# A change to a kernel

A Trainium2 kernel in raw Bass. Each change is traced through the code before it is run; then its result is given, and at the end why.

## The inputs

From the reference program:

~~~python
kernel_name = 'mk_hybrid_d1_jaxref_r8_3c020f'
~~~

The reference program's inputs, by name, type and shape:

~~~text
L0_attn_a_hidden_states: float32 [4, 512, 128]
L0_attn_a_rms1_w: float32 [128]
L0_attn_a_rms2_w: float32 [128]
L0_attn_a_in_proj_w: float32 [128, 512]
L0_attn_a_conv_w: float32 [256, 1, 4]
L0_attn_a_conv_b: float32 [256]
L0_attn_a_x_proj_w: float32 [256, 96]
L0_attn_a_dt_proj_w: float32 [64, 256]
L0_attn_a_dt_proj_b: float32 [256]
L0_attn_a_A_log: float32 [256, 16]
L0_attn_a_D_skip: float32 [256]
L0_attn_a_out_proj_w: float32 [256, 128]
L0_attn_a_router_w: float32 [128, 8]
L0_attn_a_Wg: float32 [8, 128, 512]
L0_attn_a_Wu: float32 [8, 128, 512]
L0_attn_a_Wd: float32 [8, 512, 128]
L0_attn_b_W_dq: float32 [64, 128]
L0_attn_b_W_uq: float32 [128, 64]
L0_attn_b_W_dkv: float32 [64, 128]
L0_attn_b_W_uk: float32 [128, 64]
L0_attn_b_W_uv: float32 [128, 64]
L0_attn_b_W_o: float32 [128, 128]
L0_ffn_w_gate: int32 [384, 128]
L0_ffn_w_up: int32 [384, 128]
L0_ffn_w_down: int32 [128, 384]
~~~

## The kernel

This version passes the check below. Parts that the changes do not touch are left out, as marked.

~~~python
from contextlib import ExitStack
import concourse.bass as bass
from concourse import mybir
F32 = mybir.dt.float32
BF16 = mybir.dt.bfloat16
F32R = mybir.dt.float32r
I32 = mybir.dt.int32
U32 = mybir.dt.uint32
ALU = mybir.AluOpType
ACT = mybir.ActivationFunctionType
AX = mybir.AxisListType.X
P = 128
# ... lines 13 to 16 left out
        self.eng, self.sem, self.n = eng, sem, 0
# ... lines 18 to 21 left out
def build(nc, x_in, rms1_w, rms2_w, in_proj_w, conv_w, conv_b, x_proj_w, dt_proj_w, dt_proj_b,
          A_log, D_skip, out_proj_w, router_w, Wg, Wu, Wd, W_dq, W_uq, W_dkv, W_uk, W_uv, W_o,
          w_gate, w_up, w_down, out):
    NB, L, D = x_in.shape
    NT = NB * L // P
    TB = L // P
    DI = in_proj_w.shape[1] // 2
    CT = DI // P
    NS = A_log.shape[1]
    DC = conv_w.shape[2]
    RK = dt_proj_w.shape[0]
    NE, _, FF = Wg.shape
# ... lines 34 to 39 left out
    HB = 2
    HL = HB * L
    QS = float(HS) ** -0.5
    DQ = 1.0 / 127.0
# ... lines 44 to 47 left out
    with ctx:
        def sb(name, shape, dt=F32):
            return ctx.enter_context(nc.sbuf_tensor(name, shape, dt))
        def sem(name):
            return ctx.enter_context(nc.semaphore(name))
        ps = ctx.enter_context(nc.psum_tensor("ps", [P, 8, 512], F32))
        def bank(k, n=1):
            return ps[:, k, :] if n == 1 else ps[:, k:k + n, :]
# ... lines 56 to 68 left out
        ident = sb("ident", [P, P])
# ... lines 70 to 99 left out
        at = [0]
        def carve(shape, dt=F32):
            n = 1
            for s in shape:
                n *= s
            words = n if dt != BF16 else n // 2
            a = arena[:, at[0]:at[0] + words]
            at[0] += words
            assert at[0] <= ARENA, at[0]
            if dt != F32:
                a = a.bitcast(dt)
            names = " ".join(f"a{i}" for i in range(len(shape)))
            if len(shape) == 1:
                return a
            return a.rearrange(f"p ({names}) -> p {names}", **{f"a{i}": s for i, s in enumerate(shape)})
        ipw = carve([2 * DI])
        xpw = carve([CT, RK + 2 * NS])
        dtw = carve([DI])
        opw = carve([CT, D])
        convw = carve([CT, DC])
        convb = carve([CT])
        dtb = carve([CT])
        dsk = carve([CT])
        at[0] += -at[0] % 16
        aneg = carve([CT, NS])
        convd = carve([DC, P])
# ... lines 126 to 132 stand in the diff
        xc = carve([CT, HL])
# ... lines 134 to 140 stand in the diff
        v_to = at[0]
        at[0] = scan_from
        RING, STATES, SUMS, BS = 3, 3, 4, 3
        hst = carve([STATES, CT, L])
        at[0] += 2
        hC = carve([SUMS, CT, L])
        at[0] = max(at[0], v_to)
        wint = carve([3, HID], I32)
        wflt = carve([3, HID])
        adq, auq, adkv, auk, auv, ao = (carve([P]) for _ in range(6))
        auqT, aoT, aqqT, akT, av = (carve([P]) for _ in range(5))
# ... lines 152 to 158 stand in the diff
        YR = 4
        CH = (0, 3, 8, 13, 18, NBLK)
        EARLY = 2
        tri = carve([P], BF16)
# ... lines 163 to 167 left out
        ridf = ps[:, 4, 64:64 + 2 * TH].rearrange("p (k t) -> p k t", k=2)
        req = (ps[:, 4, 128:128 + TH * NE].rearrange("p (t e) -> p t e", t=TH), carve([TH, NE]))
# ... lines 170 to 177 left out
        at[0] = ARENA - 3 * NE * FF
        xip = carve([HB, CT, L + 4])
        dts = carve([HB, L])
        at[0] = ARENA - 3 * NE * FF
# ... lines 182 to 192 left out
        at[0] = 0
# ... lines 194 to 210 left out
        at[0] = 11 * 1024 - SPARE
# ... lines 212 to 215 left out
        at[0] = HIDDEN_AT
# ... lines 217 to 220 left out
        mrow = carve([2, L], BF16)
# ... lines 222 to 226 left out
        at[0] = moe_from
# ... lines 228 to 230 left out
        at[0] = rows_at
        xg0 = carve([NBLK, NROW])
        assert rows_at + CH[EARLY] * NROW <= moe_from + CT * HL
        at[0] = rows_at + (2 * 3 * L) // 2 + 2 * L + L
# ... lines 235 to 246 left out
        bc_rows = nc.dram_tensor("bc_rows", [NB, 2 * NS, L], F32).ap()
# ... lines 248 to 266 left out
        s_ip = sem("in_proj_done")
        s_xi = sem("xi_ready")
# ... lines 269 to 275 left out
        s_dts = sem("dt_ready")
# ... lines 277 to 287 left out
        s_cs = [sem(f"c_row_spread{k}") for k in range(CS)]
        s_bs = [sem(f"b_row_spread{k}") for k in range(BS)]
        s_da = sem("dA_ready")
        s_dbx = sem("dBx_ready")
        s_scan = sem("scan_done")
        s_hc = sem("hC_ready")
# ... lines 294 to 299 stand in the diff
        s_h2 = sem("h2_ready")
        s_tr2 = sem("h2_transposed")
        s_h2T = sem("h2T_ready")
# ... lines 303 to 311 left out
        s_sl = sem("slots_ready")
        s_eb = sem("block_experts_ready")
        s_sc = [sem(f"rows_scattered{h}") for h in range(2)]
        s_xg = [[sem(f"block_rows_loaded{h}_{q}") for q in range(len(CH) - 1)] for h in range(2)]
# ... lines 316 to 349 left out
        s_vv = sem("v_ready")
        s_s1 = sem("scores_q_major")
        s_mx = sem("row_max_ready")
# ... lines 353 to 359 stand in the diff
        s_ot = sem("o_copied")
        s_ott = sem("o_transposed")
        s_yn = sem("attn_divided")
        s_ya = sem("attn_added")
        block = ctx.enter_context(nc.Block())
        def wait(eng, s, n):
            if not isinstance(n, int) or n > 0:
                eng.wait_ge(s, n)
# ... lines 368 to 379 left out
            return slice(2 * TB * h, 2 * TB * h + 2 * TB)
        DT = (2, 4, 4, 4)
        X_BANK = (4, 0, 4, 4)
# ... lines 383 to 392 stand in the diff
                sums.append(g - SUM_LAG)
            if g in on_dve:
                sums.append(g)
# ... lines 396 to 401 stand in the diff
            return len([d for d in on_dve if d <= g])
        def mamba_in(h, c):
            return h2T[:, HB + c, :] if h else xT[:, c, :]
        loads = [(w1c[:, :], rms1_w.rearrange("(p o) -> p o", o=1)),
                 (w2c[:, :], rms2_w.rearrange("(p o) -> p o", o=1)),
                 (ipw[:, :], in_proj_w), (dtw[0:RK, :], dt_proj_w), (rw[:, :], router_w),
# ... lines 408 to 426 left out
        prep += [(turn(QL), auq[:, 0:QL], ident[:], True, auqT[0:QL, :], 0),
                 (turn(P), ao[:, :], ident[:], True, aoT[:, :], 0),
# ... lines 429 to 434 left out
        NPREP = len(prep)
        PREP_AT = [2, 4, 6, 52, 54, 56]
        first_1 = NS * HB
# ... lines 438 to 450 stand in the diff
        NORM_AT = (first_1 + 6, first_1 + 7)
# ... lines 452 to 457 stand in the diff
        PAIRS, UNITS, LAG = NH // 2, (NH // 4) * TB, 2
        HP = PAIRS // 2
        uses = {"qk": "qk_rest", "o_turn": "o_add", "f_turn": "f_low"}
# ... lines 461 to 466 left out
        steps, later, use = [], [], []
        for a in range(NB * PAIRS + HP + LAG):
# ... lines 469 to 508 left out
        last = NB - 1
# ... lines 510 to 527 left out
        before = [("o_turn", last, 0), ("o_turn", last, 1)] + left
# ... lines 529 to 543 left out
        def _(sp):
            for b in range(NB):
                sp.dma_start(x[:, tiles(b), :], xd[b]).then_inc(s_x[b], 16)
            sp.wait_ge(s_w, 16 * len(loads))
# ... lines 548 to 553 left out
            ):
                sp.dma_start(dst, src).then_inc(s_aw, 16)
            sp.dma_start(wde[:, :, :].rearrange("p e (t d) -> p e t d", t=FT),
                         Wd.rearrange("e (t p) d -> p e t d", p=P)).then_inc(s_wg, 16)
            sp.wait_ge(s_zr, 1)
            for h in range(2):
                sp.dma_start(moe_rows[h].rearrange("(p q) d -> p q d", p=P),
                             blank).then_inc(s_zf, 16)
            def expert_weights(m):
                if m == 0:
                    sp.wait_ge(s_ip, 4 * HB + 10)
# ... lines 565 to 570 stand in the diff
                b, n = divmod(g, NS)
# ... lines 572 to 584 stand in the diff
            STORE_AT = {0: 0, BS: 1, 28: 2, first_1 + 2: 3}
            for g in range(NST):
                if g in STORE_AT:
                    store_rows(STORE_AT[g])
                if g % NS == 0:
                    sp.wait_ge(s_bt, 16 * (g // NS + 1))
# ... lines 591 to 593 left out
                m = g - NS * HB - 4
                if 0 <= m < 2 * NE:
                    expert_weights(m)
            spread_c(NST - 2)
            spread_c(NST - 1)
            def load_blocks(h):
# ... lines 600 to 606 stand in the diff
                    sp.dma_start(xg[h][:, CH[q]:CH[q + 1], :],
                                 moe_rows[h][CH[q] * P:CH[q + 1] * P, :].rearrange("(b p) d -> p b d", p=P)
                                 ).then_inc(s_xg[h][q], 16)
            def load_outputs(b):
                h, c = divmod(b, HB)
                for k in range(YR):
                    sp.wait_ge(s_yst[k], 16 * len([i for i in range(NBLK * (h + 1)) if i % YR == k]))
                sp.dma_start(got[b], moe_out[h][2 * c * L:2 * (c + 1) * L, :].rearrange(
# ... lines 615 to 617 left out
            def place_ones(b):
                sp.wait_ge(s_rows, 1)
                sp.wait_ge(s_kz, b + 1)
                for r in range(2):
                    sp.dma_start(kz[64 * r + QR:64 * r + QR + 24:8, kslot(b), r, :, :],
                                 onesr[0:3, :].unsqueeze(1).to_broadcast([3, PAIRS, L])).then_inc(s_ones[b], 16)
            def place_zeros(b):
                if b == 2:
                    sp.wait_ge(s_fu, tile_number(0, NB - 1, HT - 1) + 1)
# ... lines 627 to 630 left out
            def place(b, w, parts):
                g = kslot(b) if w else b % SL
                for n, part in enumerate(((0, 0, 1, 0, 2, 1, 1), (0, 1, 0, 2, 0, 1, 2))[w]):
                    if part in parts and w == 0:
                        sp.dma_start(qq[n:P:8, g, :, :], qp[:, w, part, :]).then_inc(s_qk[b][w], 16)
# ... lines 636 to 639 left out
            def place_first(b, w):
                if b >= SL:
                    sp.wait_ge(s_s2, 2 * UNITS * (b - SL + 1))
# ... lines 643 to 646 left out
                sp.wait_ge(s_qh, 2 * b + w + 1)
                place(b, w, (0,))
            def place_rest(b, w):
                sp.wait_ge(s_qp, 2 * (2 * b + w) + 2)
# ... lines 651 to 661 left out
            for b in range(NB):
                sp.wait_ge(s_fa, NB + b + 1)
                sp.dma_start(od[b], x[:, tiles(b), :]).then_inc(s_out, 16)
            sp.wait_ge(s_out, 16 * NB)
        @block.gpsimd
        def _(pool):
# ... lines 668 to 721 left out
            def scatter(h, t, k):
                pool.wait_ge(s_sl, h + 1)
# ... lines 724 to 732 left out
            def form_dx(b):
                cs = slice(b % HB * L, b % HB * L + L)
                pool.wait_ge(s_dl, b + 1)
                G.tensor_tensor(dx[:, :, cs], delta[:, :, cs], xc[:, :, cs], ALU.mult).then_inc(s_dx, 1)
            DX_AT = {NS - 4: 1, 2 * NS - 1: 2, 3 * NS - 4: 3}
            for b in range(NB):
                cs = slice(b % HB * L, b % HB * L + L)
                pool.wait_ge(s_dx, b + 1)
                for n in range(NS):
                    g = state_of(b, n)
# ... lines 743 to 745 left out
                    wait(pool, s_scan, CT * (g - RING + 1))
                    G.tensor_tensor(dBx[:, g % RING, :, :], dx[:, :, cs],
                                    bs[:, g % BS, :].unsqueeze(1).to_broadcast([P, CT, L]),
# ... lines 749 to 760 stand in the diff
                    if g == ROUTE_AT["power"]:
                        mean_powers(0)
                    j = g - SCATTER_FROM
                    if j >= 0:
                        scatter(0, j // 2, j % 2)
            for j in range(NST - SCATTER_FROM, 2 * TH):
# ... lines 767 to 790 left out
            def split_max(b, q):
                k, n = b % 2, 2 * b + q
                pool.wait_ge(s_mx, (2 * b + q + 1) * HP * TURNS)
                wait(pool, s_mt, n - 3)
# ... lines 795 to 821 left out
        def _(act):
# ... lines 823 to 829 left out
            def mamba_input(h, c, k):
                act.wait_ge(s_tr, HB * h + c + 1)
                S.activation(mamba_in(h, c), bank(k), ACT.Copy, scale=w1c[:, 0:1]).then_inc(s_xT, 1)
            for c in range(HB):
                mamba_input(0, c, c)
            def moe_input(b):
                act.wait_ge(s_tr2, b + 1)
                S.activation(h2T[:, b, :], bank((4, 5, 7, 7)[b]), ACT.Copy, scale=w2c[:, 0:1]).then_inc(s_h2T, 1)
            def prep_copies(q):
                act.wait_ge(s_wp, PREPS[q].stop)
                for n, (src, _, _, _, dst, _) in list(enumerate(prep))[PREPS[q]]:
                    if n in (NPREP - 2, NPREP - 6):
                        S.activation(dst.rearrange("p (r d j) -> p j r d", r=2, d=HS),
                                     src.rearrange("p (j r d) -> p j r d", r=2, d=HS), ACT.Copy,
                                     scale=QS if n == NPREP - 2 else 1.0).then_inc(s_wpc, 1)
                    else:
                        S.copy(dst, src).then_inc(s_wpc, 1)
            def logits(h):
                act.wait_ge(s_rt, h + 1)
                S.copy(wtok[:, tiles_of(h), :],
                       ps[:, (4, 7)[h], 0:2 * TB * NE].rearrange("p (t e) -> p t e", e=NE)).then_inc(s_rx, 1)
# ... lines 851 to 859 left out
            def squares(h):
                for c in range(HB):
                    act.wait_ge(s_r, HB * h + c + 1)
# ... lines 863 to 866 left out
            def row_copy(b):
                act.wait_ge(s_pj, b + 1)
                S.copy(dts[0:RK + 2 * NS, b % HB, :], ps[0:RK + 2 * NS, X_BANK[b], :]).then_inc(s_dts, 1)
            def relu_abs(c, e):
# ... lines 871 to 874 left out
                else:
                    S.activation(delta[:, e, L:HL], bank(DT[c] + e), ACT.Relu, bias=dtb[:, e:e + 1]).then_inc(s_dtr, 1)
# ... lines 877 to 892 left out
            def inputs_0():
                for c in range(HB):
                    banks = ((2, 3, 4, 5), (6, 7, 0, 1))[c]
                    for e in range(CT):
                        act.wait_ge(s_ip, 4 * c + e + 1)
                        S.copy(xip[:, c, e, 4:4 + L], bank(banks[e])).then_inc(s_xi, 1)
                    for e in range(CT):
                        act.wait_ge(s_ip, 4 * c + 2 + e + 1)
# ... lines 901 to 917 left out
            def silu_z(e, c, src):
                S.activation(zr[:, e, c * L:c * L + L], src, ACT.Silu).then_inc(s_zs, 1)
            def silus_1():
                act.wait_ge(s_xi, 2 * HB + 8)
# ... lines 922 to 924 left out
                act.wait_ge(s_ip, 4 * HB + 10)
                for e in range(CT):
                    silu_conv(e, 1, bank(5 - e))
                for e in range(CT):
# ... lines 929 to 948 stand in the diff
                    act.wait_ge(s_dx, c + 1)
                    S.copy(xc[:, e, cs], bank(5)).then_inc(s_xi, 1)
                elif what == "silu":
                    silus_1()
                elif what == "rows":
                    row_copy(HB + c)
                elif what == "relu":
# ... lines 956 to 958 left out
                    S.activation(zr[:, e, L:HL], bank(DT[HB + c] + e), ACT.Relu, bias=dtb[:, e:e + 1]).then_inc(s_dtr, 1)
                    if e == CT - 1:
                        ch.link(last)
                elif what == "exp":
                    ch.link(S.activation(xT[:, :, :], xT[:, :, :], ACT.Exp, scale=-1.0))
                elif what == "log":
# ... lines 965 to 973 stand in the diff
                wait(act, s_scan, CT * (g - 1) + e + 1)
                S.activation(bank(6 + e), delta[:, e, c * L:c * L + L], ACT.Exp,
                             scale=aneg[:, e, n:n + 1]).then_inc(s_da, 1)
            for g in range(NST):
# ... lines 978 to 986 stand in the diff
                    squares(0)
                if g in NORM_AT:
                    norm_h2(g - NORM_AT[0])
                if g - 2 in PREP_AT:
                    prep_copies(PREP_AT.index(g - 2))
                if g in COPY_AT:
                    copy_ahead(*COPY_AT[g])
                if g == ROUTE_AT["input"]:
                    moe_input(0)
                    moe_input(1)
                if g == ROUTE_AT["logits"]:
# ... lines 998 to 1002 left out
            def clear_keys(b):
                S.copy(kz[:, kslot(b), :, :, :].rearrange("p r j l -> p (r j l)").bitcast(F32).rearrange(
                    "p (n l) -> p n l", l=L // 2),
                       zeror[:, :].bitcast(F32).unsqueeze(1).to_broadcast([P, 2 * PAIRS, L // 2])).then_inc(s_kz, 1)
# ... lines 1007 to 1010 left out
            def turn(b):
                act.wait_ge(s_at, b + 1)
                wait(act, s_av, b)
                S.copy(xA[:, 0:L], bank(7)).then_inc(s_axT, 1)
            def first_part(b, w):
# ... lines 1016 to 1018 left out
                S.copy(qp[:, w, 0, :], bank(7)).then_inc(s_qh, 1)
            def vals(b):
                act.wait_ge(s_av, b + 1)
                act.wait_ge(s_vpad, b + 1)
                S.copy(vv[:, b, :, :, 0:HS], bank(7).rearrange("p (t h d) -> p t h d", t=TB, d=HS)).then_inc(s_vv, 1)
            def place_max(b, q):
# ... lines 1025 to 1036 stand in the diff
                    wait(act, s_pv, c - 2)
                    if c == 2:
                        act.wait_ge(s_xr, NB)
                act.wait_ge(s_s2, 2 * c + q + 1)
                S.activation(pts[c % 3][:, 2 * q:2 * q + 2, kt * P:L], ps[:, 2 * q:2 * q + 2, kt * P:L],
                             ACT.Exp).then_inc(s_ex, 1)
            def outputs(c):
                if c % TB == TB - 1:
                    b, n = c // UNITS, c // TB
                    act.wait_ge(s_pv, c + 1)
                    wait(act, s_ott, b * TB)
                    S.copy(ot[:, n % 4, :], bank(6)).then_inc(s_ot, 1)
            def f_turn(p, b):
                act.wait_ge(s_ft, p * NB + b + 1)
                S.copy(ffn_input(p, b)[0], bank(7)).then_inc(s_fxT, 1)
            parts = dict(f_turn=f_turn, turn=turn, qk=first_part, vals=vals, place_max=place_max, scores=exps, values=outputs,
                         h2turn=lambda c: moe_input(HB + c), route=lambda: logits(1), top_a=lambda: router_exp(1))
            def tile_silu(n):
                act.wait_ge(s_fg, n + 1)
                wait(act, s_fh, n - 1)
                S.activation(fsg[:, n % 2, :], bank(n % 2), ACT.Silu, scale=DQ).then_inc(s_fs, 1)
# ... lines 1058 to 1062 left out
            def block_input(i):
# ... lines 1064 to 1066 left out
                S.activation(xh[:, i % 2, :], ps[:, 5, 0:P], ACT.Copy,
                             scale=w2c[:, 0:1]).then_inc(s_xh, 1)
            def block_weights(i):
# ... lines 1070 to 1073 left out
                if i == 0:
                    act.wait_ge(s_hc, len(on_dve))
                    act.wait_ge(s_hp, len(on_pool))
# ... lines 1077 to 1085 left out
            for m, what in enumerate(items):
                act.wait_ge(s_g, m + 1)
                wait(act, s_hm, m - 1)
                S.activation(sg[:, m % 2, :], bank(m % 2), ACT.Silu,
                             scale=1.0 if what[0] == "block" else DQ).then_inc(s_sg, 1)
# ... lines 1091 to 1107 left out
        def _(dve):
# ... lines 1109 to 1127 left out
            def norm_start(h):
# ... lines 1129 to 1134 left out
                V.tensor_scalar(small[:, 1, sl], mv[:, sl, 1], 1.0 + EPS, EPS * EPS, ALU.mult, ALU.add).then_inc(s_var, 1)
# ... lines 1136 to 1168 left out
            def top_b(h):
                sl = tiles_of(h)
                dve.wait_ge(s_re, h + 1)
                wait(dve, s_rk, h)
# ... lines 1173 to 1189 left out
            def find_slots(h, ranks):
# ... lines 1191 to 1208 left out
                V.tensor_copy(slotu[:, h, :, :], slotf[:, :, :]).then_inc(s_sl, 1)
            def rank_bank(h):
                return ps[:, (5, 7)[h], 0:(TH + 1) * NE].rearrange("p (t e) -> p t e", e=NE)
            def conv_1(b, acc, turn):
                V.tensor_scalar(acc, xip[:, b % HB, 1, 1:1 + L], convw[:, 1, 0:1], None, ALU.mult).then_inc(s_cc, 1)
                for k in range(1, DC):
                    dve.wait_ge(s_cc, (DC - 1) * turn + k)
                    V.scalar_tensor_tensor(acc, xip[:, b % HB, 1, 1 + k:1 + k + L], convw[:, 1, k:k + 1], acc,
                                           ALU.mult, ALU.add).then_inc(s_cd if k == DC - 1 else s_cc, 1)
            def first_conv(b):
                dve.wait_ge(s_xi, 2 * b + 2)
# ... lines 1220 to 1228 left out
            def form_delta(b):
# ... lines 1230 to 1237 left out
                else:
                    V.tensor_tensor(delta[:, :, cs], zr[:, :, L:HL], xT[:, :, :], ALU.add).then_inc(s_dl, 1)
            def add_residual(h):
                for c in range(HB):
                    b = HB * h + c
                    dve.wait_ge(s_op, b + 1)
                    V.tensor_tensor(r[:, tiles(b), :], bank(OUT_BANK[b]).rearrange("p (j d) -> p j d", j=TB),
                                    r[:, tiles(b), :], ALU.add).then_inc(s_r, 1)
            def residual_moments(h):
                dve.wait_ge(s_r, HB * h + HB)
# ... lines 1248 to 1253 left out
            def h2_norm(h, asked):
                dve.wait_ge(s_rstd, asked)
                dve.wait_ge(s_sc[0], 16 * 2 * TH)
                for c in range(HB):
                    for j in range(TB):
                        t = TB * (HB * h + c) + j
                        last = V.tensor_scalar(nb[:, c, j, :], r[:, t, :], small[:, 2, t:t + 1], None, ALU.mult)
# ... lines 1261 to 1263 left out
            V.tensor_tensor(dx[:, :, 0:L], delta[:, :, 0:L], xc[:, :, 0:L], ALU.mult).then_inc(s_dx, 1)
            def scan(g, e):
                dve.wait_ge(s_da, CT * g + e + 1)
                if e == 0:
                    dve.wait_ge(s_dbx, g + 1)
# ... lines 1269 to 1280 stand in the diff
                dve.wait_ge(s_scan, CT * g + CT)
                wait(dve, s_ys, k - SUMS + 1)
# ... lines 1283 to 1291 stand in the diff
                V.tensor_tensor(zs[:, :, cs], bank(0, 2), (zs, zr)[h][:, :, cs], ALU.mult).then_inc(s_yg, 1)
            for g in range(NST):
                b, n = divmod(g, NS)
# ... lines 1295 to 1373 left out
            def rest_part(b, w):
                dve.wait_ge(s_qh, 2 * b + w + 1)
                wait(dve, s_qp, 2 * (2 * b + w - 2) + 2)
                V.tensor_tensor(qr[:, w, :], bank(7), qp[:, w, 0, :], ALU.subtract).then_inc(s_qr, 1)
            def maxima(b, j, n):
# ... lines 1379 to 1382 left out
                wait(dve, s_mx, m - 1)
# ... lines 1384 to 1390 left out
            def finish(b, qt):
# ... lines 1392 to 1396 left out
                wait(dve, s_ya, n - TB)
                V.tensor_tensor(yn[:, qt, :].rearrange("p (h d) -> p h d", d=HS), o[:, :, 0:HS],
                                rs[:, qt, :].unsqueeze(2).to_broadcast([P, NH, HS]), ALU.mult).then_inc(s_yn, 1)
# ... lines 1400 to 1424 left out
            for m, what in enumerate(items):
                dve.wait_ge(s_sg, m + 1)
                dve.wait_ge(s_u2, m + 1)
                if what[0] == "block":
                    i = what[1]
                    wait(dve, s_dn, i - 1)
                    V.tensor_tensor(hs[:, i % 2, :], sg[:, m % 2, :], bank(2 + m % 2), ALU.mult).then_inc(s_hm, 1)
# ... lines 1432 to 1434 left out
                else:
                    b, f = what[1:]
                    wait(dve, s_fd, b)
                    V.tensor_tensor(fh0[:, f, :], sg[:, m % 2, :], bank(2 + m % 2), ALU.mult).then_inc(s_hm, 1)
# ... lines 1439 to 1449 left out
        def _(pe):
            T = nc.tensor
            def mm(o, l, rr, start=True, stop=True):
                return T.matmul(o, l, rr, start=start, stop=stop)
# ... lines 1454 to 1461 left out
            def prepare(q):
                pe.wait_ge(s_wflt, 1)
                pe.wait_ge(s_aw, 16 * 9)
                wait(pe, s_wpc, PREPS[q].start)
                for o, l, rr, turned, _, _ in prep[PREPS[q]]:
                    (T.transpose(o, l, rr) if turned else mm(o, l, rr)).then_inc(s_wp, 1)
# ... lines 1468 to 1472 left out
            def router(h):
                pe.wait_ge(s_h2T, HB * h + HB)
# ... lines 1475 to 1479 left out
            def rank(h):
# ... lines 1481 to 1488 left out
            def x_proj(h, c):
# ... lines 1490 to 1494 left out
            def dt_proj(h, c):
                pe.wait_ge(s_dts, HB * h + c + 1)
                for e in range(CT):
                    mm(bank(DT[HB * h + c] + e), dtw[0:RK, e * P:e * P + P], dts[0:RK, c, :]).then_inc(s_dtp, 1)
            def out_proj(h, behind=None):
# ... lines 1500 to 1512 left out
            def inputs_0():
                for c in range(HB):
                    pe.wait_ge(s_xT, c + 1)
                    banks = ((2, 3, 4, 5), (6, 7, 0, 1))[c]
                    for m in range(4):
                        mm(bank(banks[m]), ipw[:, m * P:m * P + P], mamba_in(0, c)).then_inc(s_ip, 1)
                pe.wait_ge(s_dconst, 1)
                for c in range(HB):
                    pe.wait_ge(s_xi, 2 * c + 2)
                    taps(bank((2, 6)[c]), c, range(DC)).then_inc(s_cv, 1)
# ... lines 1523 to 1532 left out
            def taps_1(o, c, some):
                for k in some:
                    last = mm(o, convd1[:, k, :], xip[:, c, 1, 1 + k:1 + k + L], start=(k == 0), stop=(k == DC - 1))
                return last
            def ahead(what, c, e):
                if what == "xi":
                    pe.wait_ge(s_dtr, CT)
                    if (c, e) == (1, 1):
                        pe.wait_ge(s_wpc, PREPS[2].stop)
                    else:
                        wait(pe, s_xi, 4 + 2 * c + e if c or e else 0)
                    mm(bank(XI_BANK[c][e]), ipw[:, e * P:e * P + P], mamba_in(1, c)).then_inc(s_ip, 1)
# ... lines 1545 to 1554 stand in the diff
                        pe.wait_ge(s_xi, 4 + (5, 8)[c])
                        taps_1(bank(5 - c), c, (0, 1))
                    else:
                        taps_1(bank(5 - c), c, (2, 3)).then_inc(s_ip, 1)
                elif what == "taps":
                    if e == 0:
                        pe.wait_ge(s_xi, 4 + (3, 7)[c])
                        taps(bank(5), c, (0, 1))
                    else:
                        taps(bank(5), c, (2, 3)).then_inc(s_ip, 1)
# ... lines 1565 to 1575 left out
            def skip(b):
                c = b % HB
                for e in range(CT):
                    mm(bank(e), dskd[:, e, :], xc[:, e, c * L:c * L + L], stop=False)
            def ysum(g):
                if g in on_pool:
                    pe.wait_ge(s_hp, pool_count(g))
                else:
                    pe.wait_ge(s_hc, dve_count(g))
                src = hC[:, slot(g), :, :]
# ... lines 1586 to 1591 stand in the diff
                if g in on_dve:
                    ysum(g)
            inputs_0()
            skip(0)
            for g in range(NST):
                if g:
                    b, n = divmod(g - 1, NS)
# ... lines 1599 to 1605 stand in the diff
                    if g >= first_1:
                        pe.wait_ge(s_sl, 1)
                    prepare(q)
                if g in AHEAD:
                    ahead(*AHEAD[g])
                if g == ROUTE_AT["h2turn"]:
                    pe.wait_ge(s_dl, NB)
                    pe.wait_ge(s_r, HB)
# ... lines 1614 to 1620 left out
            def block_turn(i):
# ... lines 1622 to 1625 left out
                wait(pe, s_xh, i)
                if i == 0:
                    pe.wait_ge(s_zs, 2 * NB)
                T.transpose(ps[:, 5, 0:P], xg[h][:, k, 0:D], ident[:]).then_inc(s_xt, 1)
            out_proj(1, block_turn)
            def turn_last(c):
                pe.wait_ge(s_r, NB)
                wait(pe, s_h2T, HB + c)
# ... lines 1634 to 1637 left out
            def gate_up(i):
# ... lines 1639 to 1641 left out
                wait(pe, s_sg, m - 1)
# ... lines 1643 to 1646 left out
                wait(pe, s_hm, m - 1)
# ... lines 1648 to 1651 left out
            def down(i, e):
                pe.wait_ge(s_hm, item("block", i) + 1)
                wait(pe, s_yb, i)
# ... lines 1655 to 1670 left out
            def qk(b, w):
                bank7((s_qh, s_qr), (2 * b + w + 1,) * 2)
                pe.wait_ge(s_axT, b + 1)
                mm(bank(7), (wqq, mT)[w][:], xA[:, 0:L]).then_inc(s_aq, 1)
# ... lines 1675 to 1679 left out
            def maxima(b, j, n):
# ... lines 1681 to 1687 left out
                wait(pe, s_mx, m - 1)
# ... lines 1689 to 1693 left out
            def place_max(b, q):
# ... lines 1695 to 1697 left out
                for qt in range(TB):
                    last = T.transpose(max_rows[:, qt * P:qt * P + P],
                                       m3[:, b % 2, q, qt, :, :, :].rearrange("p r c j -> p (r c j)"), identb[:])
                last.then_inc(s_mt, 1)
            def scores(c, q):
                b, u, kt = c // UNITS, c // TB % 4, c % TB
# ... lines 1704 to 1710 stand in the diff
                       qq[:, b % SL, 2 * u + q, kt * P:L], stop=False)
                for r in range(2):
                    last = mm(ps[:, 2 * q + r, kt * P:kt * P + P], identb[:], kmask[:], start=False)
                last.then_inc(s_s2, 1)
            def values(c):
# ... lines 1716 to 1719 left out
                if kt == 0:
                    wait(pe, s_ot, c // TB)
# ... lines 1722 to 1747 left out
            def moe_tile(b, f):
                m = item("tile", b, f)
                pe.wait_ge(s_fxl, b + 1)
                wait(pe, s_sg, m - 1)
                two_parts(bank(m % 2), wgT, f, 0, b).then_inc(s_g, 1)
                wait(pe, s_hm, m - 1)
                two_parts(bank(2 + m % 2), wuT, f, 0, b).then_inc(s_u2, 1)
            def ffn_tile(p, b, f):
                n = tile_number(p, b, f)
                pe.wait_ge(s_fxl, p * NB + b + 1)
                wait(pe, s_fh, n - 1)
                two_parts(bank(n % 2), wgT, f, p, b).then_inc(s_fg, 1)
                two_parts(bank(2 + n % 2), wuT, f, p, b).then_inc(s_fu, 1)
            def ffn_down(p, b):
# ... lines 1762 to 1766 left out
                else:
                    pe.wait_ge(s_fh, tile_number(p, b, HT - 1) + 1)
                    wait(pe, s_fa, q - 1 if p else b)
# ... lines 1770 to 1826 left out
~~~

## The check

Each version is built for the chip and then run in the instruction-level simulator with its race detector on. The run must end, and the outputs must be finite and agree with the reference within bounds. A version can fail by a data race, a semaphore race, a deadlock, NaN or inf, wrong values, a read of memory that it has not written, or a refusal by the build. The simulator fills memory that was never written with NaN and refuses most reads of bytes that still belong to an earlier tile.

## Change 1, to the kernel above

~~~diff
--- before.py
+++ after.py
@@ -126,7 +126,8 @@
         dskd = carve([CT, P])
         CS = 3
         cs_rows = carve([CS, L])
-        at[0] += 2 * NS + L
+        ctok = carve([HB, TB, 2 * NS])
+        at[0] += 2 * NS + L - HB * TB * 2 * NS
         assert at[0] == H2T_AT
         h2T = carve([NB, L])
         moe_from = at[0]
@@ -134,7 +135,7 @@
         zs = carve([CT, HL])
         delta = carve([CT, HL])
         dx = carve([CT, HL])
-        convd1 = carve([DC, P])
+        turned_0 = convd1 = carve([DC, P])
         scan_from = at[0]
         v = carve([HB, CT, L])
         u = carve([HB, CT, L])
@@ -152,7 +153,7 @@
         z_at = at[0] - 11 * P - 2 * 3 * HID
         zr = arena[:, z_at:z_at + CT * HL].rearrange("p (e l) -> p e l", e=CT)
         bs = carve([BS, L])
-        at[0] += L
+        turned_1 = carve([DC, P])
         dBx = carve([RING, CT, L])
         TH = NT // 2
         NBLK = TH * 2 + NE - 1
@@ -294,6 +295,11 @@
         s_hp = sem("hC_on_pool_ready")
         s_cp = sem("c_row_copied")
         s_ys = sem("y_summed")
+        s_ct = sem("c_rows_turned")
+        s_ctk = sem("c_by_token_copied")
+        s_ht = sem("state_turned")
+        s_hs = sem("turned_state_scaled")
+        s_hy = sem("turned_state_summed")
         s_yg = sem("y_gated")
         s_op = sem("out_proj_done")
         s_r = sem("residual_ready")
@@ -353,7 +359,7 @@
         s_m3 = sem("max_parts_ready")
         s_mt = sem("max_transposed")
         s_mr = sem("max_rows_ready")
-        s_mp = [[sem(f"max_rows_placed{b}_{q}") for q in range(2)] for b in range(NB)]
+        s_mp = [sem(f"max_rows_placed{q}") for q in range(2)]
         s_s2 = sem("scores_k_major")
         s_ex = sem("exp_done")
         s_pv = sem("pv_done")
@@ -383,10 +389,14 @@
         OUT_BANK = (4, 5, 6, 7)
         def state_of(b, n):
             return b * NS + n
-        ON_POOL, POOL_LAG, SUM_LAG = ((1, 3, 6, 8, 11, 13), (1, 3, 6, 8, 11, 13), (1, 3, 6, 8, 11, 13), (1, 6)), 2, 2
+        POOL_LAG, SUM_LAG = 2, 2
+        ON_POOL = ((1, 3, 6, 8, 11, 13), (1, 3, 6, 8, 11, 13), (1, 3, 6, 8, 10, 13), ())
+        TURNED = ((), (), (4, 9, 11), (2, 4, 6, 8, 10, 12))
         NST = NB * NS
         on_pool = [g for g in range(NST) if g % NS in ON_POOL[g // NS]]
-        on_dve = [g for g in range(NST) if g not in on_pool]
+        on_turn = [g for g in range(NST) if g % NS in TURNED[g // NS]]
+        on_dve = [g for g in range(NST) if g not in on_pool and g not in on_turn]
+        with_row = [g for g in range(NST) if g not in on_turn]
         sums = []
         for g in range(NST):
             if g - SUM_LAG in on_pool:
@@ -396,6 +406,19 @@
         def slot(g):
             return (sums.index(g) + 1) % SUMS
         LAST_FREE = SUMS - 1
+        def row_slot(g):
+            return with_row.index(g) % CS
+        def row_count(g):
+            return 16 * (with_row.index(g) // CS + 1)
+        def turn_count(g):
+            return len([t for t in on_turn if t <= g])
+        def sum_count(b):
+            return len([k for k in sums if k < state_of(b, NS)])
+        def c_bank(g):
+            return 2 + dve_count(g) % 2 if g < HB * NS else 2
+        def turned_chunk(j):
+            return (turned_0, turned_1)[j // 2][:, 2 * (j % 2):2 * (j % 2) + CT, :].rearrange("p e c -> p (e c)")
+        TURN_BANK = (3, 5)
         def pool_count(g):
             return len([p for p in on_pool if p <= g])
         def dve_count(g):
@@ -438,13 +461,13 @@
         AHEAD = {3: ("xi", 0, 0), 5: ("xi", 0, 1), 7: ("xi", 1, 0), 8: ("xi", 1, 1), 9: ("taps", 0, 0), 10: ("taps", 0, 1),
                  11: ("z", 0, 0), 12: ("taps1", 0, 0), 13: ("taps1", 0, 1), 14: ("z", 0, 1), 15: ("taps", 1, 0),
                  16: ("taps", 1, 1), 18: ("taps1", 1, 0), 19: ("taps1", 1, 1), 22: ("x_proj", 0, 0), 24: ("dt_proj", 0, 0),
-                 28: ("x_proj", 1, 0), 30: ("dt_proj", 1, 0), first_1 + 2: ("out_proj", 0, 0), 58: ("z", 1, 0), 60: ("z", 1, 1)}
+                 28: ("x_proj", 1, 0), 30: ("dt_proj", 1, 0), first_1 + 2: ("out_proj", 0, 0), 58: ("z", 1, 0), 61: ("z", 1, 1)}
         COPY_AT = {5: ("xi", 0, 0), 7: ("xi", 0, 1), 9: ("xi", 1, 0), 10: ("xi", 1, 1), 12: ("conv", 0, 0),
                    13: ("z", 0, 0), 15: ("conv", 0, 1), 16: ("z", 0, 1), 21: ("silu", 0, 0), 24: ("rows", 0, 0),
                    26: ("relu", 0, 0), 27: ("relu", 0, 1), 28: ("exp", 0, 0), 29: ("log", 0, 0), 30: ("rows", 1, 0),
-                   32: ("relu", 1, 0), 33: ("relu", 1, 1), 34: ("exp", 1, 0), 35: ("log", 1, 0)}
+                   32: ("relu", 1, 0), 33: ("relu", 1, 1), 34: ("exp", 1, 0), 35: ("log", 1, 0), 60: ("z", 1, 0)}
         SILU_AT = 21
-        XI_BANK, Z_BANK = ((5, 5), (5, 4)), ((4, 4), (5, 4))
+        XI_BANK, Z_BANK = ((5, 5), (5, 4)), ((4, 4), (4, 4))
         DELTA_AT = {4: 1, 30: 2, 36: 3}
         RESIDUAL_AT = first_1 + 3
         SQUARES_AT = first_1 + 4
@@ -452,6 +475,7 @@
         ROUTE_AT = {"power": first_1 + 6, "h2turn": first_1 + 8, "input": first_1 + 9, "router": first_1 + 10,
                     "logits": first_1 + 11, "top_a": first_1 + 12, "exp": first_1 + 13, "top_b": first_1 + 14,
                     "rank": first_1 + 15, "slots": first_1 + 17}
+        TOKENS_AT = first_1 + 1
         SCATTER_FROM = first_1 + 18
         turns = (((0, 0, 0), (0, 2, P)), ((1, 0, 0), (1, 2, P)), ((0, 1, 0), (1, 1, 2 * P)), ((0, 3, 0),), ((1, 3, 0),))
         TURNS = len(turns)
@@ -565,6 +589,7 @@
                     sp.wait_ge(s_cd, HB)
                     sp.wait_ge(s_dtp, CT * NB)
                     sp.wait_ge(s_bt, 16 * NB)
+                    sp.wait_ge(s_ct, 1)
                 k, w = divmod(m, 2)
                 sp.dma_start(wgu[:, k, w, :], (Wg, Wu)[w][k]).then_inc(s_wg, 16)
             def spread_b(g):
@@ -572,13 +597,17 @@
                 wait(sp, s_dbx, g - BS + 1)
                 sp.dma_start(bs[:, g % BS, :], bc_rows[b, n:n + 1, :].to_broadcast([P, L])).then_inc(s_bs[g % BS], 16)
             def spread_c(g):
+                if g in on_turn:
+                    return
                 b, n = divmod(g, NS)
-                if g - CS in on_pool:
-                    sp.wait_ge(s_hp, pool_count(g - CS))
-                else:
-                    wait(sp, s_cp, dve_count(g - CS))
-                sp.dma_start(cs_rows[:, g % CS, :], bc_rows[b, NS + n:NS + n + 1, :].to_broadcast([P, L])
-                             ).then_inc(s_cs[g % CS], 16)
+                q = with_row.index(g)
+                if q >= CS:
+                    if with_row[q - CS] in on_pool:
+                        sp.wait_ge(s_hp, pool_count(with_row[q - CS]))
+                    else:
+                        sp.wait_ge(s_cp, dve_count(with_row[q - CS]))
+                sp.dma_start(cs_rows[:, q % CS, :], bc_rows[b, NS + n:NS + n + 1, :].to_broadcast([P, L])
+                             ).then_inc(s_cs[q % CS], 16)
             def store_rows(b):
                 sp.wait_ge(s_dts, b + 1)
                 sp.dma_start(bc_rows[b], dts[RK:RK + 2 * NS, b % HB, :]).then_inc(s_bt, 16)
@@ -600,7 +629,7 @@
                 sp.wait_ge(s_sc[h], 16 * 2 * TH)
                 if h == 0:
                     sp.wait_ge(s_dx, NB)
-                    sp.wait_ge(s_ys, NST - NS + 1)
+                    sp.wait_ge(s_ys, sum_count(NB - 2) + 1)
                 for q in range(len(CH) - 1):
                     if h == 0 and q == EARLY:
                         sp.wait_ge(s_op, NB)
@@ -749,12 +778,12 @@
                                     ALU.mult).then_inc(s_dbx, 1)
                     p = g - POOL_LAG
                     if p in on_pool:
-                        pool.wait_ge(s_cs[p % CS], 16 * (p // CS + 1))
+                        pool.wait_ge(s_cs[row_slot(p)], row_count(p))
                         pool.wait_ge(s_scan, CT * p + CT)
                         k = sums.index(p)
                         wait(pool, s_ys, k - SUMS + 1)
                         G.tensor_tensor(hC[:, slot(p), :, :], hst[:, p % STATES, :, :],
-                                        cs_rows[:, p % CS, :].unsqueeze(1).to_broadcast([P, CT, L]),
+                                        cs_rows[:, row_slot(p), :].unsqueeze(1).to_broadcast([P, CT, L]),
                                         ALU.mult).then_inc(s_hp, 1)
                     if g in DX_AT:
                         form_dx(DX_AT[g])
@@ -929,20 +958,21 @@
                     silu_z(e, 0, zr[:, e, 0:L])
                 S.preload_act_table_set("natural_log_exp_and_others")
             def late_silus():
-                for e in range(CT):
-                    act.wait_ge(s_ip, 4 * HB + 11 + e)
-                    silu_z(e, 1, bank(Z_BANK[1][e]))
+                act.wait_ge(s_xi, 2 * HB + 9)
+                silu_z(0, 1, zr[:, 0, L:HL])
+                act.wait_ge(s_ip, 4 * HB + 12)
+                silu_z(1, 1, bank(4))
             copied = [0]
-            def product_made():
+            def product_made(n=0):
                 copied[0] += 1
-                act.wait_ge(s_ip, 4 * HB + copied[0])
+                act.wait_ge(s_ip, 4 * HB + (n or copied[0]))
             def copy_ahead(what, c, e):
                 cs = slice(c * L, c * L + L)
                 if what == "xi":
                     product_made()
                     S.copy(xip[:, c, e, 4:4 + L], bank(XI_BANK[c][e])).then_inc(s_xi, 1)
                 elif what == "z":
-                    product_made()
+                    product_made(11 * c)
                     S.copy(zr[:, e, cs], bank(Z_BANK[c][e])).then_inc(s_xi, 1)
                 elif what == "conv":
                     product_made()
@@ -965,9 +995,20 @@
                     S.activation(xT[:, :, :], xT[:, :, :], ACT.Ln, bias=1.0).then_inc(s_u, 1)
             inputs_0()
             def copy_c(g):
-                act.wait_ge(s_cs[g % CS], 16 * (g // CS + 1))
-                wait(act, s_hc, dve_count(g) - 2)
-                S.copy(bank(2 + dve_count(g) % 2), cs_rows[:, g % CS, :]).then_inc(s_cp, 1)
+                act.wait_ge(s_cs[row_slot(g)], row_count(g))
+                wait(act, s_hc, dve_count(g) - (2 if g < HB * NS else 1))
+                S.copy(bank(c_bank(g)), cs_rows[:, row_slot(g), :]).then_inc(s_cp, 1)
+            def c_by_token():
+                act.wait_ge(s_ct, 1)
+                S.copy(ctok[:, :, :, :].rearrange("p c j n -> p (c j n)"),
+                       ps[:, 3, 0:HB * TB * 2 * NS]).then_inc(s_ctk, 1)
+            def scale_turned(g, j):
+                b, n = divmod(g, NS)
+                k = turn_count(g) - 1
+                act.wait_ge(s_ht, 2 * k + j // 2 + 1)
+                wait(act, s_hy, TB * (k - 1) + j + 1)
+                S.activation(turned_chunk(j), ps[:, TURN_BANK[j // 2], CT * P * (j % 2):CT * P * (j % 2) + CT * P], ACT.Copy,
+                             scale=ctok[:, b % HB, j, NS + n:NS + n + 1]).then_inc(s_hs, 1)
             def decay(g, e):
                 b, n = divmod(g, NS)
                 c = b % HB
@@ -978,9 +1019,19 @@
                 if g % NS == 0:
                     act.wait_ge(s_dl, g // NS + 1)
                 decay(g, 0)
+                if g - 2 in on_turn:
+                    scale_turned(g - 2, 0)
+                if g - 3 in on_turn:
+                    scale_turned(g - 3, 2)
                 decay(g, 1)
+                if g - 2 in on_turn:
+                    scale_turned(g - 2, 1)
+                if g - 3 in on_turn:
+                    scale_turned(g - 3, 3)
                 if g in on_dve:
                     copy_c(g)
+                if g == TOKENS_AT + 2:
+                    c_by_token()
                 if g < NS:
                     second_softplus(g)
                 if g == SQUARES_AT:
@@ -1025,12 +1076,12 @@
                 n = 2 * b + q
                 act.wait_ge(s_mt, n + 1)
                 if b:
-                    act.wait_ge(s_mp[b - 1][q], 32)
+                    act.wait_ge(s_mp[q], 32 * b)
                 S.copy(mrow[0:6 * HP, q, :], max_rows).then_inc(s_mr, 1)
                 act.wait_ge(s_mr, n + 1)
                 for r in range(2):
                     act.dma_start(qq[64 * r + QR:64 * r + QR + 24:8, b % SL, HP * q:HP * q + HP, :],
-                                  mrow[3 * HP * r:3 * HP * (r + 1), q, :]).then_inc(s_mp[b][q], 16)
+                                  mrow[3 * HP * r:3 * HP * (r + 1), q, :]).then_inc(s_mp[q], 16)
             def exps(c, q):
                 kt = c % TB
                 if q == 0:
@@ -1269,12 +1320,14 @@
                     if g >= STATES:
                         if g - STATES in on_pool:
                             dve.wait_ge(s_hp, pool_count(g - STATES))
+                        elif g - STATES in on_turn:
+                            dve.wait_ge(s_ht, 2 * turn_count(g - STATES))
                         else:
                             dve.wait_ge(s_hc, dve_count(g - STATES))
                 V.tensor_tensor_scan(hst[:, g % STATES, e, :], bank(6 + e), dBx[:, g % RING, e, :], 0.0,
                                      ALU.mult, ALU.add).then_inc(s_scan, 1)
             def weigh(g):
-                if g in on_pool:
+                if g not in on_dve:
                     return
                 k = sums.index(g)
                 dve.wait_ge(s_cp, dve_count(g))
@@ -1283,9 +1336,10 @@
                 if k == LAST_FREE:
                     dve.wait_ge(s_dl, HB)
                 V.tensor_tensor(hC[:, slot(g), :, :], hst[:, g % STATES, :, :],
-                                bank(2 + dve_count(g) % 2).unsqueeze(1).to_broadcast([P, CT, L]), ALU.mult).then_inc(s_hc, 1)
+                                bank(c_bank(g)).unsqueeze(1).to_broadcast([P, CT, L]), ALU.mult).then_inc(s_hc, 1)
             def gate(b):
-                dve.wait_ge(s_ys, state_of(b, NS))
+                dve.wait_ge(s_ys, sum_count(b))
+                wait(dve, s_hy, TB * turn_count(state_of(b, NS) - 1))
                 h, c = divmod(b, HB)
                 cs = slice(c * L, c * L + L)
                 dve.wait_ge(s_zs, 2 * max(b + 1, HB))
@@ -1545,10 +1599,9 @@
                 elif what == "z":
                     if c == 0:
                         pe.wait_ge(s_xi, 4 + (4, 6)[e])
-                    elif e == 0:
-                        pe.wait_ge(s_sl, 1)
                     else:
                         pe.wait_ge(s_wpc, NPREP)
+                        pe.wait_ge(s_xi, 4 + 8 + e)
                     mm(bank(Z_BANK[c][e]), ipw[:, (2 + e) * P:(3 + e) * P], mamba_in(1, c)).then_inc(s_ip, 1)
                 elif what == "taps1":
                     if e == 0:
@@ -1586,6 +1639,37 @@
                 for e in range(CT):
                     last = mm(bank(e), ident[:], src[:, e, :], start=False, stop=(g % NS == NS - 1))
                 last.then_inc(s_ys, 1)
+            def turn_c():
+                pe.wait_ge(s_dts, NB)
+                pe.wait_ge(s_hc, dve_count(HB * NS - 1))
+                for c in range(HB):
+                    for j in range(TB):
+                        at = (TB * c + j) * 2 * NS
+                        last = T.transpose(ps[:, 3, at:at + 2 * NS], dts[RK:RK + 2 * NS, c, j * P:j * P + P],
+                                           ident[RK:RK + 2 * NS, RK:RK + 2 * NS])
+                last.then_inc(s_ct, 1)
+            def turn_state(g):
+                k = turn_count(g) - 1
+                pe.wait_ge(s_scan, CT * g + CT)
+                pe.wait_ge(s_ctk, 1)
+                wait(pe, s_hs, TB * k)
+                pe.wait_ge(s_r, HB)
+                if g > ROUTE_AT["input"]:
+                    pe.wait_ge(s_h2T, HB)
+                if g > ROUTE_AT["rank"]:
+                    pe.wait_ge(s_sl, 1)
+                for j in range(TB):
+                    for e in range(CT):
+                        o = CT * P * (j % 2) + e * P
+                        last = T.transpose(ps[:, TURN_BANK[j // 2], o:o + P], hst[:, g % STATES, e, j * P:j * P + P], ident[:])
+                    if j % 2:
+                        last.then_inc(s_ht, 1)
+            def sum_turned(g, j):
+                pe.wait_ge(s_hs, TB * (turn_count(g) - 1) + j + 1)
+                for e in range(CT):
+                    last = mm(ps[:, e, j * P:j * P + P], turned_chunk(j)[:, e * P:e * P + P], ident[:],
+                              start=False, stop=False)
+                last.then_inc(s_hy, 1)
             def sum_up(g):
                 if g - SUM_LAG in on_pool:
                     ysum(g - SUM_LAG)
@@ -1599,7 +1683,17 @@
                     if b and n == 0:
                         pe.wait_ge(s_yg, b)
                         skip(b)
+                    if g - 1 in on_turn:
+                        turn_state(g - 1)
+                    if g - 3 in on_turn:
+                        sum_turned(g - 3, 0)
+                        sum_turned(g - 3, 1)
                     sum_up(g - 1)
+                    if g - 3 in on_turn:
+                        sum_turned(g - 3, 2)
+                        sum_turned(g - 3, 3)
+                if g == TOKENS_AT:
+                    turn_c()
                 if g in PREP_AT:
                     q = PREP_AT.index(g)
                     pe.wait_ge(s_dtr, CT)
@@ -1704,7 +1798,7 @@
                 if c == q == 0:
                     pe.wait_ge(s_fh, tile_number(0, NB - 1, HT - 1) + 1)
                 if c % (UNITS // 2) == 0 and q == 0:
-                    pe.wait_ge(s_mp[b][u // 2], 32)
+                    pe.wait_ge(s_mp[u // 2], 32 * (b + 1))
                 wait(pe, s_ex, 2 * (c - 1) + q + 1)
                 for r in range(2):
                     mm(ps[:, 2 * q + r, kt * P:L], kz[:, kslot(b), r, 2 * u + q, kt * P:kt * P + P],
~~~

### Trace

1. The diff in order.
- `ctok` [HB,TB,2*NS] goes into an SBUF gap before `h2T`. `turned_0` aliases `convd1`, and `turned_1` takes the L-word gap after `bs`.
- Five semaphores are added (`s_ct`, `s_ctk`, `s_ht`, `s_hs`, `s_hy`), and `s_mp` shrinks from 2*NB to 2.
- `ON_POOL` changes and `TURNED` appears, with `row_slot`, `row_count`, `turn_count`, `sum_count`, `c_bank`, `turned_chunk` and `TURN_BANK` (3, 5).
- `AHEAD` z(1,1) moves 60 to 61, `COPY_AT` gains 60, `Z_BANK[1]` becomes (4,4), and `TOKENS_AT` appears.
- SP: an `s_ct` wait before expert weights, row slots in `spread_c`, and `sum_count` in `load_blocks`. Pool: row slots.
- ACT: `late_silus`, `product_made(n)`, `copy_c`, `c_by_token`, `scale_turned`, and `s_mp` counts.
- DVE: the `scan` wait, `weigh`, and `gate`.
- PE: z waits, `turn_c`, `turn_state`, `sum_turned`, and the `s_mp` wait.

2. Sizes. The code fixes HB=2. NB=4 follows from four-entry tables such as `DT`. The 16 SUMS per batch and L=512 (one bank) give TB=4, CT=2, NS=16, NST=64, first_1=32. `ctok` is 2*4*32=256 words inside a gap of 544, and the later `+=` restores the same offset, so the `H2T_AT` assertion still holds. `turned_1` is 4*128=512 words, equal to L. No layout grows. Semaphores: +5 −6, so one fewer.

3. The lists. Turned states: 36, 41, 43, then 50, 52, 54, 56, 58, 60. Pool states in batch 2: 33, 35, 38, 40, 42, 45; batch 3 has none. `on_dve` takes the rest, 47 and 63 included, so the `stop` in `ysum` at g%NS==15 still falls on a summed state, after the last turned sums (43 at PE iteration 46, 60 at iteration 63).

4. Is `turned_0` overwritten while `taps_1` still reads `convd1`? The last `taps1` is at PE 19. `silus_1` on ACT waits `s_ip` 4*HB+10, which counts it, and the first `scale_turned(36, 0)` is at ACT 38. Closed.

5. C rows. `spread_c` uses q%CS and waits for the consumer of `with_row[q-CS]`: `s_hp` for Pool, `s_cp` for the ACT copy. Readers wait `row_count` on `s_cs[row_slot]`, and a slot gets its next DMA only after that reader. Each count of 16 therefore belongs to one DMA.

6. `s_mp[q]`. ACT waits 32*b before issuing two DMAs of batch b, so batch b's increments start only after all of b−1's arrived. PE waits 32*(b+1). No increment of another batch can fill that count.

7. z in bank 4. `s_xi` reaches 4+8=12 before g=60. z(1,0) at PE 58 waits `NPREP` and 12, ACT copies at 60 after `s_ip` 8+11, making 13, and z(1,1) at PE 61 waits 13. `late_silus` waits 13 and then 8+12. For c==0, `product_made(0)` falls back to `copied[0]`. Consistent.

8. `turn_c` at PE 33 waits `s_dts` 4 and `s_hc` through state 31, so bank 3 is no longer read by `weigh`. `c_bank` is 2 from g=32 on, with `copy_c` waiting for the previous weigh. `expert_weights(0)` waits `s_ct` before overwriting the `dts` region. The operand starts at partition RK; the Trainium skill's TensorE page wants operand starts at 0/32/64/96. RK is `dt_proj_w.shape[0]`, 64 by the printed input shapes, so this start is legal. The order of `weigh` in the DVE loop is also left out.

9. Numbers of the new path. Transposing a [channels, tokens] state gives tokens on partitions. ACT scales it with C per token, and `mm(..., turned_chunk, ident)` turns it back and adds to bank e at columns j*P. State 36: `s_ht` 1 and 2, `s_hs` 1..4, `s_hy` 1..4. `scan(39)` waits `s_ht` 2, and `gate` waits the `s_hy` total. The algebra is right.

10. Who else uses bank 5 while turned states go through `TURN_BANK[1]`? The list: `OUT_BANK[1]` = 5 (closed by `pe.wait_ge(s_r, HB)`), `rank_bank(0)` = bank 5 at 47 (for g > 47, closed by `s_sl`), and `moe_input(1)`, which reads `bank((4, 5, 7, 7)[b])`, bank 5.
The h2 turn comes at `ROUTE_AT["h2turn"]` = 40 on PE; ACT copies at `ROUTE_AT["input"]` = 41. The guard is `if g > ROUTE_AT["input"]: pe.wait_ge(s_h2T, HB)`.

11. Run the guard for each state. g=36, at PE 37, precedes the h2 turn; its four scales are seen by `sum_turned(36, ...)` at PE 39, before PE 40. g=43: 43 > 41, so the wait is present. g=41: `turn_state(g - 1)` runs at PE iteration 42 with g=41, and 41 > 41 is false. The `s_h2T` wait is skipped.

12. Does another wait order state 41 behind `moe_input(1)`? Its waits are `s_scan` 84, `s_ctk` 1, `s_hs` 4 (state 36, ACT 38 and 39), and `s_r` 2. `s_scan` 84 needs `scan(41, 1)`, which needs `decay(41, 1)`. On ACT at g=41 that decay is issued before `moe_input(0)` and `moe_input(1)`, so it says nothing about the copies. The `router` at 42, which waits `s_h2T`, stands later in the PE iteration than `turn_state`. PE 41 only sums state 38 from Pool. No path is printed from the bank 5 copy to the PE write.

13. Consequence. PE writes `ps[:, 5, ...]` for j=2 and 3 while ACT may still read, or not yet have read, the h2 transpose in bank 5. The Trainium skill's PSUM page says that a TensorE write and a ScalarE read of one bank and quadrant at the same time is a collision that hardware does not arbitrate. The tile data of h2 may also be overwritten before its copy.

14. Remaining: `load_blocks(0)` waits `sum_count(2)+1`, the first sum of batch 3, behind `skip(3)` on PE, so `xc` is done. `turned_1` is new in its gap and no printed alias reaches it early.

15. Weighing. The unordered access in bank 5 for state 41 exists on every schedule, since no chain of waits closes it; a race detector needs no unlucky timing. The RK partition start, 64, should bring no build refusal. The forecast is a data race: PE's transpose of state 41 into bank 5 against ACT's `moe_input(1)`.

Verdict before the run: it fails with a data race (chance of passing: 12 in 100).

### Result

The version failed with a data race.

~~~text
PsumBankConflict: PSUM bank conflict (core 0): Activation READ(ps) and the earlier PE WRITE(ps) both use PSUM bank 5, partitions 0-31, and nothing orders them: the earlier instruction is PE instruction #221 and engine Activation is only synchronized with PE instructions through #211.
Prior Instruction I-6317 :  PE Matmult out=[dt.float32@ps_set+2944:[[4096, 128], [1, 128]]] in=[dt.float32@ident_set:[[128, 128], [1, 128]], dt.float32@arena_set+17808:[[44000, 128], [1, 128]]] start_tensor_calc=True stop_tensor_calc=True is_transpose=True tile_size=(128, 128) tile_position=(0, 0)  update:S[state_turned]++1
Current Instruction I-1830 : ACT Activation wait:S[h2_transposed]>=2 out=[dt.float32@arena_set+4624:[[44000, 128], [1, 512]]] in=[dt.float32@ps_set+2560:[[4096, 128], [1, 512]], 0, dt.float32@w2c_set:[[1, 128], [1, 1]], 0] func=ActivationFunctionType.Copy  update:S[h2T_ready]++1
~~~

## Trying a fix

Step 11 found it. The PE write at 2944 is bank 5, column 384: the last transpose of state 41, updating `state_turned`. The `Activation` with `h2_transposed` >= 2 is `moe_input(1)`. The guard must start at `h2turn`, 40; the `rank` guard has the same off-by-one, latent at 47.

~~~diff
--- before.py
+++ after.py
@@ -1655,7 +1655,7 @@
                 wait(pe, s_hs, TB * k)
                 pe.wait_ge(s_r, HB)
-                if g > ROUTE_AT["input"]:
+                if g >= ROUTE_AT["h2turn"]:
                     pe.wait_ge(s_h2T, HB)
-                if g > ROUTE_AT["rank"]:
+                if g >= ROUTE_AT["rank"]:
                     pe.wait_ge(s_sl, 1)
                 for j in range(TB):
~~~

State 41 now waits for `s_h2T` 2, so its transposes follow both h2 copies. The copies need only the h2 turn of PE iteration 40, already issued before iteration 42, so no cycle appears. State 47 is not turned, so the `rank` edit adds no wait. The remaining risk is a second fault in left-out code: the banks of `prep` at 52 to 56, or the output of `squares`. Chance of passing: 77 in 100.

The patched version passed the check.

The run confirms that state 41 waiting on `s_h2T` removes the conflict; the patched version was not run on a chip. The patch cures the fault by ordering that turn behind both `moe_input` copies, and gives up only their overlap. "must start at `h2turn`, 40" is too strong: a start at 41 serves, as state 40 is not turned. The `rank` hunk adds no wait, since state 47 is not turned, and is unproven.

## Why change 1 failed

The deciding rule is the PSUM page's, cited in step 13: software must order a TensorE write behind a ScalarE read of the same bank and quadrant. Before the change no turned state was written to bank 5. After the h2 turn, the `router` wait on `s_h2T` came first in PE's queue, ahead of `rank` and z(1,0), the next printed uses of that bank. A chip could return wrong data, or lose the h2 transpose before its copy (not run).

The trace in hindsight. The forecast of a data race was right. Steps 11 and 12 decided it, and both hold: the first found the guard false for state 41, the second ruled out the other waits. Step 2 misnames one thing: `SUMS` is 4 in the code, and its "16 SUMS per batch" should read NS, the states per batch; the verdict does not rest on that name. Step 8 left the place of `weigh` open; the patched version, which differs in two comparisons, shows that the check accepts it. Step 12's place of the `router` call rests on left-out lines, though its wait on `s_h2T` is printed.

To carry over. When a change puts new writes into a PSUM bank that another step uses at a fixed iteration, evaluate the guard that adds the wait at the exact boundary iteration, and then look for any other wait that orders that writer behind the reader.
